# A change to a kernel

A Trainium2 kernel in raw Bass. Each change is traced through the code before it is run; then its result is given, and at the end why.

## The inputs

From the reference program:

~~~python
kernel_name = 'mk_gnn_resnorm_d4_gnn_r64_75c7e6'
~~~

The reference program's inputs, by name, type and shape:

~~~text
x: float32 [50000, 128]
src: int32 [12500]
dst: int32 [12500]
edge_weight: float32 [12500]
L0_gnn_W1: float32 [128, 128]
L0_gnn_b1: float32 [128]
L0_gnn_W2: float32 [256, 128]
L0_gnn_b2: float32 [128]
L0_gnn_W3: float32 [128, 128]
L0_gnn_b3: float32 [128]
L1_gnn_W_ih: float32 [512, 128]
L1_gnn_W_hh: float32 [512, 128]
L1_gnn_b_ih: float32 [512]
L1_gnn_b_hh: float32 [512]
L1_gnn_W1: float32 [128, 128]
L1_gnn_b1: float32 [128]
L1_gnn_W2: float32 [128, 128]
L1_gnn_b2: float32 [128]
L1_gnn_W3: float32 [128, 128]
L1_gnn_b3: float32 [128]
L2_gnn_W0: float32 [384, 128]
L2_gnn_b0: float32 [128]
L2_gnn_W1: float32 [384, 128]
L2_gnn_b1: float32 [128]
L2_gnn_W2: float32 [384, 128]
L2_gnn_b2: float32 [128]
L3_gnn_W1: float32 [128, 128]
L3_gnn_b1: float32 [128]
L3_gnn_W2: float32 [128, 128]
L3_gnn_b2: float32 [128]
~~~

## The kernel

This version passes the check below. Parts that the changes do not touch are left out, as marked.

~~~python
from contextlib import ExitStack
import numpy as np
import concourse.bass as bass
import concourse.mybir as mybir
F32 = mybir.dt.float32
BF16 = mybir.dt.bfloat16
I32 = mybir.dt.int32
U32 = mybir.dt.uint32
ALU = mybir.AluOpType
ACT = mybir.ActivationFunctionType
AX = mybir.AxisListType.X
P = 128
N = 50000
E = 12500
D = 128
BLK = 512
Q = BLK // P
NB = 25
EP = NB * BLK
T = EP // P
HI, LO = 98, 512
PAD = HI * LO - 1
DP = 125
DB = N // (DP * Q)
LA, LB, NA, NBL, TA, TB, LM, D0, DE, D1, D2, D3, LNS, LNDA, LNDB, XA, XB = range(17)
EPS = 1e-5
# ... lines 27 to 33 stand in the diff
 R_DINV1B, R_DINV3B, R_INVOUT, R_ENDD_SRC, R_ENDS_SRC, R_CNTD_SRC, R_POSS) = range(15)
RF = 16
(C_SAMED, C_W, C_D1A, C_D1B, C_D3A, C_D3B, C_INVOUT, C_SAMES, C_INVIN) = range(9)
CF = 9
class Steps:
    def __init__(self, sems, base, lanes):
        self.sems, self.base = sems, base
# ... lines 41 to 47 left out
    def after(self, name, c, i):
        eng, k = self.where[name, c]
        return self.sems[eng][c], i * len(self.order[eng, c]) + (self.base[eng][c] + k + 1)
    def did(self, name, c):
        eng, k = self.where[name, c]
        assert self.next[eng, c] % len(self.order[eng, c]) == k, (name, c)
        self.next[eng, c] += 1
        return self.sems[eng][c]
    def close(self, rounds):
        for (eng, c), names in self.order.items():
            self.base[eng][c] += rounds[c] * len(names)
class Arrivals:
    def __init__(self, sem, base=0):
        self.sem, self.base = sem, base
    def after(self, i, dmas=1):
        return self.sem, i * (16 * dmas) + (self.base + 16 * dmas)
    def close(self, n, dmas=1):
        self.base += 16 * dmas * n
class PairArrivals:
    def __init__(self, sems):
        self.sems, self.base = sems, [0, 0]
    def after(self, i, place, dmas=1):
        return self.sems[place], i * (8 * dmas) + (self.base[place] + (16 - 8 * place) * dmas)
    def close(self, n, dmas=1):
        for place in range(2):
            self.base[place] += 16 * dmas * ((n + 1 - place) // 2)
def build(nc, a, out, upto=99, dbg=None):
    ctx = ExitStack()
    with ctx:
        def sb(name, shape, dt=F32):
            return ctx.enter_context(nc.sbuf_tensor(name, shape, dt))
        def sem(name):
            return ctx.enter_context(nc.semaphore(name))
        def dram(name, shape, dt=F32):
# ... lines 82 to 90 left out
        tab_f0, tab_f1 = dram("tab_f0", [EP + P, D]), dram("tab_f1", [EP + P, D])
# ... lines 92 to 101 left out
        before = sb("before", [P, P])
        above = sb("above", [P, P])
        ones = sb("ones", [P, LO])
        mhalf = sb("mhalf", [P, LO])
# ... lines 106 to 110 left out
        W = {n: sb("w_" + n, [P, P]) for n in wnames}
# ... lines 112 to 114 left out
        IX = {n: sb("ix_" + n, [P, T], I32) for n in ["xa", "xb", "end_f", "end_bb", "end_ba", "dst_in_s", "out_a", "out_b"]}
        K = [ctx.enter_context(nc.psum_tensor(f"bank{k}", [P, BLK], F32)) for k in range(8)]
# ... lines 117 to 123 left out
        lane_sems = {e: {c: sem(f"{e}_{names_of[c]}") for c in cs} for e, cs in uses.items()}
        lane_base = {e: {c: PRIME for c in cs} for e, cs in uses.items()}
        arr = {n: {c: Arrivals(sem(f"{n}_arrived_{names_of[c]}")) for c in cs}
# ... lines 127 to 129 left out
        stored = {n: {c: Arrivals(sem(f"{n}_stored_{names_of[c]}")) for c in cs}
                  for n, cs in {"v": (LA, LB), "x": (LA, LB), "r": (LA, LB, LM, D3)}.items()}
# ... lines 132 to 134 left out
        s_pool, s_dve, s_pe, s_act = sem("pool_setup"), sem("dve_setup"), sem("pe_setup"), sem("act_setup")
        cnt = {"pool": 0, "dve": 0, "pe": 0, "act": 0}
        handle = {"pool": s_pool, "dve": s_dve, "pe": s_pe, "act": s_act}
        class Mark:
            def __init__(self, eng):
# ... lines 140 to 145 stand in the diff
        scans, carries = [0], [0]
        def per(cs, name, shape=(P, BLK), dt=F32):
            return {c: sb(f"{name}_{names_of[c]}", list(shape), dt) for c in cs}
        GI = [[per(AB, f"row_ids{m}_{b}", (P, Q), I32) for m in range(2)] for b in range(2)]
# ... lines 150 to 154 left out
        R = per((D0, D1, D2, D3), "out_rows")
        DX = per((D0, D1, D2), "dense_x")
        XR = sb("dense_rows", [P, BLK])
        H = sb("dense_h", [P, BLK])
        NORMED = (NA, NBL, D0, D1, D2, D3)
        ST = per(NORMED, "stats", (P, Q, 6))
        MV = per(NORMED, "mean_var", (P, Q, 2))
# ... lines 162 to 173 left out
        def transposes(dst, src, rows=P):
# ... lines 175 to 177 left out
        def to_rows(dst, src, rows=P):
            for q in range(Q):
                last = nc.tensor.transpose(dst[0:rows, q * D:(q + 1) * D], src[:, q * rows:(q + 1) * rows], ident[:])
            return last
# ... lines 182 to 186 left out
        LN_IN = lambda t: [("stats" + t, "dve"), ("aggr" + t, "dve"), ("eps" + t, "dve"), ("neg" + t, "dve"), ("norm" + t, "act")]
# ... lines 188 to 221 left out
        def ln_neg(dve, S, c, i, pp):
            g, o = in_group(c)
            nc.vector.scalar_tensor_tensor(NM[c][0:pp, :], MV[c][0:pp, :, 0], -1.0, RR[g][0:pp, o:o + Q], ALU.mult, ALU.mult).then_inc(S.did("neg", c), 1)
        def ln_norm(act, S, c, i, src, dst, pp):
            g, o = in_group(c)
            act.wait_ge(*S.after("neg", c, i))
            for q in range(Q):
                last = nc.scalar.activation(dst[0:pp, q * D:(q + 1) * D], src[0:pp, q * D:(q + 1) * D], ACT.Identity,
# ... lines 230 to 241 stand in the diff
                ln_neg(dve, S, c, i, pp)
        LSTM = [("gate_i", "pe"), ("sig_i", "act"), ("gate_g", "pe"), ("tanh_g", "act"), ("cell", "dve"),
                ("gate_o", "pe"), ("sig_o", "act"), ("tanh_c", "act"), ("h", "dve")]
# ... lines 245 to 248 left out
        def function(act, S, c, i, name, f, bias, src, dst, before_, w):
            for b in before_:
                act.wait_ge(*S.after(b, c, i))
            if bias is None:
                ins = nc.scalar.activation(dst[:, 0:w], src[:, 0:w], f)
            else:
                ins = nc.scalar.activation(dst[:, 0:w], src[:, 0:w], f, bias=B[bias][:])
            ins.then_inc(S.did(name, c), 1)
# ... lines 257 to 262 left out
        def gather(pool, S, c, i, j, free, streams, b=0, ahead=1):
# ... lines 264 to 281 left out
        PAIRS = NB // 2
        TURNS = {LA: NB - PAIRS, LB: PAIRS}
        def in_turns(eng, body):
            with eng.Fori(0, PAIRS) as i:
                body(i, (LA, LB))
            body(PAIRS, (LA,))
        def loads_and_stores(sp, load, store, finish):
            load(0, (LA, LB))
            with sp.Fori(0, PAIRS - 1) as i:
                load(i + 1, (LA, LB))
                store(i, (LA, LB))
            load(PAIRS, (LA,))
            store(PAIRS - 1, (LA, LB))
            store(PAIRS, (LA,))
            finish()
        def start_sums(dve):
            for m in range(2):
                last = nc.vector.memset(ZM[m][:, BLK - 1:BLK], 0.0)
            last.then_inc(sums_cleared, 1)
            scans[0] += 1
            dve.wait_ge(sums_cleared, scans[0])
        DENSE = {D0: LN_IN("") + [("lnB", "pe"), ("xf", "act")] + LSTM,
                 DE: [("r1", "pe"), ("ra1", "act"), ("y", "pe"), ("ya", "act"), ("z", "dve")],
# ... lines 305 to 311 stand in the diff
        zin = {D1: Z[DE], D2: Z[D1], D3: Z[D2]}
        def dense_pe(pe, S, i, part):
            if part == 0:
                pe.wait_ge(*S.after("z", D1, i - 1))
                pe.wait_ge(*S.after("va2", D2, i - 1))
                to_rows(KD[D2], zin[D2], DP).then_inc(S.did("lnT", D2), 1)
                pe.wait_ge(*S.after("h", D0, i - 1))
# ... lines 319 to 321 left out
                nc.tensor.matmul(KD[D1][:, 0:WD], W["W0x"][:], DX[D1][:, 0:WD], start=True, stop=True).then_inc(S.did("u0", D1), 1)
# ... lines 323 to 349 left out
        def dense_act(act, S, i, part):
# ... lines 351 to 372 left out
            if part == 7:
                ln_norm(act, S, D1, i, KD[D1], R[D1], DP)
                act.wait_ge(*stored["r"][D3].after(i - 1))
                ln_norm(act, S, D3, i, KD[D3], R[D3], DP)
                function(act, S, D1, i, "xf", ACT.Copy, None, KD[D1], DX[D1], ["lnB"], WD)
        def dense_dve(dve, S, i, part):
            if part == 0:
# ... lines 380 to 386 stand in the diff
                dve.wait_ge(*S.after("u2", D1, i))
                dve.wait_ge(*S.after("lnT", D2, i))
                nc.vector.scalar_tensor_tensor(Z[D1][:, 0:WD], KD[D1][:, 0:WD], B["L2_b2"][:, 0:1], DX[D1][:, 0:WD],
                                               ALU.add, ALU.add).then_inc(S.did("z", D1), 1)
# ... lines 391 to 397 stand in the diff
                dve.wait_ge(*S.after("va2", D2, i))
                dve.wait_ge(*S.after("lnT", D3, i))
                nc.vector.tensor_tensor(Z[D2][:, 0:WD], B2[D2][:, 0:WD], DX[D2][:, 0:WD], ALU.add).then_inc(S.did("z", D2), 1)
                dve.wait_ge(*S.after("r1", DE, i))
                hidden(dve, S, D0, i, B2[D0], H, WD)
        PARTS = range(8)
        def dense_load(sp, S, i, block_no):
            sp.wait_ge(*S.after("norm", D0, i - 1))
            sp.dma_start(XR[0:DP, :], x_in[block_no]).then_inc(arr["x"][D0].sem, 16)
# ... lines 407 to 440 stand in the diff
                dense_load(sp, S, 0, 0)
            for i in range(head):
                dense_load(sp, S, i + 1, i + 1)
                dense_store(sp, S, i, None)
# ... lines 445 to 450 left out
        def dense_close(S, rounds):
            S.close({c: rounds for c in DENSE})
            arr["x"][D0].close(rounds)
            stored["r"][D3].close(rounds)
        def setup():
            with ExitStack() as loc:
                def lb(name, shape, dt=F32):
                    return loc.enter_context(nc.sbuf_tensor(name, shape, dt))
# ... lines 459 to 462 left out
                cols = lb("cols", [P, 7, T])
# ... lines 464 to 469 left out
                with nc.Block() as block:
                    @block.gpsimd
                    def _(pool):
                        nc.gpsimd.iota(iota_i[:], pattern=[[1, LO]], base=0, channel_multiplier=0)
                        nc.gpsimd.iota(pidx_i[:], pattern=[[0, 1]], base=0, channel_multiplier=1).then_inc(s_pool, 1)
                        nc.gpsimd.memset(ones[:], 1.0).then_inc(s_pool, 1)
                        nc.gpsimd.memset(mhalf[:], -0.5).then_inc(s_pool, 1)
                        nc.gpsimd.memset(zero[:], 0.0).then_inc(s_pool, 1)
                        for e in ("pool", "gather"):
                            for c in uses[e]:
                                pool.sem_inc(lane_sems[e][c], PRIME)
# ... lines 481 to 568 left out
                    def _(pe):
# ... lines 570 to 586 left out
                        for k in range(3):
                            last = nc.tensor.matmul(K[6][:, k:k + 1], whT[:, k, :], zero[:, 0:1], start=True, stop=True)
# ... lines 589 to 592 left out
                    def _(act):
                        act.wait_ge(s_pe2, 1)
                        nc.scalar.activation(whT[:].rearrange("p a b -> p (a b)"), K[7][:, 0:3 * P], ACT.Copy).then_inc(s_act, 1)
                        for c in uses["act"]:
                            act.sem_inc(lane_sems["act"][c], PRIME)
                sort(cols, loc)
        def sort(cols, loc):
            def lb(name, shape, dt=F32):
                return loc.enter_context(nc.sbuf_tensor(name, shape, dt))
            oneh = [[lb(f"oneh{b}_{k}", [P, HI], BF16) for k in range(2)] for b in range(2)]
            onel = [[lb(f"onel{b}_{k}", [P, LO], BF16) for k in range(2)] for b in range(2)]
            onehf = [lb(f"onehf{b}", [P, HI]) for b in range(2)]
            onelw = [lb(f"onelw{b}", [P, LO]) for b in range(2)]
            hist = lb("hist", [HI, 3, LO])
            base = lb("base", [HI, 2, LO])
            rowtot = lb("rowtot", [HI, 2])
            rowbase = lb("rowbase", [HI, 2])
            nt = lb("nt", [HI, LO, NF])
            t1 = lb("t1", [HI, LO])
# ... lines 612 to 617 stand in the diff
                    with dve.Fori(0, T // 2) as i:
                        for b in range(2):
                            t = i * 2 + b
# ... lines 621 to 628 left out
                    for k in range(3):
                        last = nc.vector.tensor_copy(hist[:, k, :], K[k][0:HI, :])
                    last.then_inc(s_dve, 1)
                @block.tensor
                def _(pe):
                    for k in range(3):
                        last = nc.tensor.matmul(K[k][0:HI, :], zerob[:, 0:HI], zerob[:], start=True, stop=False)
# ... lines 636 to 643 left out
                    for k in range(3):
                        last = nc.tensor.matmul(K[k][0:HI, :], zerob[:, 0:HI], zerob[:], start=False, stop=True)
                    last.then_inc(hist_done, 1)
            d0 = 10
            with nc.Block() as block:
                @block.vector
                def _(dve):
                    n = [d0]
                    def link(ins):
                        n[0] += 1
                        ins.then_inc(s_dve, 1)
                        dve.wait_ge(s_dve, n[0])
# ... lines 656 to 658 left out
                    for k in range(2):
                        link(nc.vector.tensor_tensor_scan(t1[:], ones[0:HI, :], hist[:, k, :], rowbase[:, k:k + 1], ALU.mult, ALU.add))
                        nc.vector.tensor_tensor(base[:, k, :], t1[:], hist[:, k, :], ALU.subtract)
                        link(nc.vector.tensor_scalar(t2[:], hist[:, k, :], 1.0, None, ALU.min))
                        link(nc.vector.scalar_tensor_tensor(t3[:], t1[:], float(-1 - EP), t2[:], ALU.add, ALU.mult))
                        link(nc.vector.tensor_scalar(nt[:, :, N_ENDD + k], t3[:], float(EP), None, ALU.add))
                        link(nc.vector.tensor_scalar(t4[:], hist[:, k, :], 1.0, None, ALU.max))
# ... lines 666 to 693 stand in the diff
            pair = [dict(onehf=[lb(f"onehf_b{b}k{k}", [P, HI]) for k in range(2)], kbc=[lb(f"kbc_b{b}k{k}", [P, P]) for k in range(2)],
                         keys=lb(f"keys_b{b}", [P, 2, 1]), ohT=lb(f"ohT_b{b}", [HI, 2, P])) for b in range(2)]
            pick = [lb(f"pick{k}", [P, LO]) for k in range(2)]
            tie = [lb(f"tie{k}", [P, P]) for k in range(2)]
            acc = [lb(f"acc{k}", [P, 2]) for k in range(2)]
# ... lines 699 to 704 stand in the diff
                def body(i, more):
                    for u in range(RANK_TILES):
                        t = i * RANK_TILES + u
                        dense_part(i, 2 * u)
                        now(t, u % 2, lambda: ahead(t + 1, (u + 1) % 2) if more or u < RANK_TILES - 1 else None,
                            lambda: dense_part(i, 2 * u + 1))
# ... lines 711 to 714 left out
            with nc.Block() as block:
                @block.vector
                def _(dve):
                    def ahead(t, b):
# ... lines 719 to 726 left out
                        nc.vector.tensor_copy(pair[b]["keys"][:], cols[:, 0:2, bass.ds(t, 1)]).then_inc(S.did("hots", NA), 1)
                    def now(t, b, prepare, between):
                        dve.wait_ge(*S.after("hots", NA, t))
                        dve.wait_ge(*S.after("ohT", NA, t))
                        for k in range(2):
# ... lines 732 to 749 stand in the diff
                    def ahead(t, b):
                        pe.wait_ge(*S.after("hots", NA, t))
                        pe.wait_ge(*S.after("ohT", NA, t - 1))
                        for k in range(2):
                            pe.wait_ge(*S.after("tie", k, t - 1))
                        for k in range(2):
                            nc.tensor.transpose(keys_T[0:HI, 2 * k * P:(2 * k + 1) * P], pair[b]["onehf"][k][:], ident[:])
                            last = nc.tensor.transpose(keys_T[:, (2 * k + 1) * P:(2 * k + 2) * P], pair[b]["kbc"][k][:], ident[:])
                        last.then_inc(S.did("trans", NA), 1)
                    def now(t, b, prepare, between):
                        pe.wait_ge(*S.after("ohT", NA, t))
                        for k in range(2):
# ... lines 762 to 772 stand in the diff
                    def ahead(t, b):
                        act.wait_ge(*S.after("trans", NA, t))
                        for k in range(2):
                            act.wait_ge(*S.after("look", k, t - 2))
                        nc.scalar.activation(pair[b]["ohT"][:], keys_T[0:HI, :].rearrange("h (k m) -> h k m", k=2)[:, :, 0:P],
                                             ACT.Copy).then_inc(S.did("ohT", NA), 1)
                    def now(t, b, prepare, between):
# ... lines 780 to 830 stand in the diff
                    pool.sem_inc(copied, 1)
                    with pool.Fori(0, T // G) as r:
                        pool.wait_ge(copied, r * 3 + 1)
                        pool.sem_inc(pool_passed, 1)
                        nc.gpsimd.tensor_copy(idx_g[:], idx_i[:, 0:2, bass.ds(r * G, G)]).then_inc(copied, 1)
                        pool.wait_ge(copied, r * 3 + 2)
                        pool.sem_inc(pool_passed, 1)
# ... lines 838 to 846 left out
                        for dst, side, src in ((R_DINV1A, 0, N_DINV1), (R_DINV3A, 0, N_DINV3), (R_INVIN, 0, N_INVIN),
                                               (R_ENDD_DST, 0, N_ENDD), (R_ENDS_DST, 0, N_ENDS),
                                               (R_DINV1B, 1, N_DINV1), (R_DINV3B, 1, N_DINV3), (R_INVOUT, 1, N_INVOUT),
                                               (R_ENDD_SRC, 1, N_ENDD), (R_ENDS_SRC, 1, N_ENDS)):
                            nc.gpsimd.tensor_copy(view[:, :, dst:dst + 1], got[side][:, :, src:src + 1])
# ... lines 852 to 857 stand in the diff
                        nc.gpsimd.tensor_copy(idx_g[:], idx_i[:, 2:4, bass.ds(r * G, G)]).then_inc(copied, 1)
                        pool.wait_ge(copied, r + ((T // G) * 3 + 2))
                        pool.sem_inc(pool_passed, 1)
# ... lines 861 to 895 left out
                def _(pe):
                    pe.wait_ge(setup_dma.sem, SD + 16 + 32)
                    fields = [(rd_c, R_DST), (rd_c, R_W), (rd_c, R_DINV1A), (rd_c, R_DINV1B), (rd_c, R_DINV3A), (rd_c, R_DINV3B),
                              (rd_c, R_INVOUT), (rs_c, R_SRC), (rs_c, R_INVIN)]
                    for n, (src, f) in enumerate(fields):
                        last = nc.tensor.transpose(K[n // 4][0:T, (n % 4) * P:(n % 4 + 1) * P], src[:, :, f], ident[:])
                        if n % 4 == 3 or n == 8:
                            last.then_inc(rows_T, 1)
                @block.scalar
                def _(act):
                    for n in range(3):
                        w = 4 if n < 2 else 1
                        act.wait_ge(rows_T, n + 1)
                        nc.scalar.activation(sd_r[:, 4 * n:4 * n + w, :].rearrange("t a b -> t (a b)"), K[n][0:T, 0:w * P], ACT.Copy).then_inc(rows_done, 1)
                @block.gpsimd
                def _(pool):
                    nc.gpsimd.iota(e_pos_i[:], pattern=[[P, T]], base=0, channel_multiplier=1).then_inc(copied, 1)
# ... lines 913 to 915 left out
                    def link(ins):
                        n[0] += 1
                        ins.then_inc(lists_dve, 1)
                        dve.wait_ge(lists_dve, n[0])
# ... lines 920 to 946 left out
        whT = sb("whT", [P, 3, P])
        b3raw = sb("b3raw", [P, 1])
        sem_loads, loads2 = sem("edges_loaded"), sem("weights_loaded")
# ... lines 950 to 956 stand in the diff
        setup()
        if upto <= 0:
            return
# ... lines 960 to 967 left out
        ZM = [sb(f"sums{m}", [P, BLK]) for m in range(2)]
        OX, OV = per(AB, "out_x"), per(AB, "out_v")
        R.update(per((LA, LB, NA, NBL, LM), "out_rows"))
        V_IN = {c: (LV[c], sb(f"in_v1_{names_of[c]}", [P, BLK])) for c in AB}
# ... lines 972 to 976 left out
        def edge_stage(tab):
# ... lines 978 to 980 left out
            KK = [[K[4 * c + m] for m in range(4)] for c in range(2)]
            with nc.Block() as block:
                @block.gpsimd
                def _(pool):
                    def body(i, cs):
                        for c in cs:
                            gather(pool, S, c, i, i * 2 + c, "inT", [("xa", a["x"], G1[c], arr["g1"][c].sem), ("xb", a["x"], G2[c], arr["g2"][c].sem)])
                    in_turns(pool, body)
                @block.sync
                def _(sp):
                    def load(i, cs):
                        for c in cs:
                            sp.wait_ge(*S.after("scan", c, i - 1))
                            sp.dma_start(LT[c][:], bcast(C_SAMED, i * 2 + c)).then_inc(arr["same"][c].sem, 16)
# ... lines 995 to 1003 left out
                    def finish():
                        for c in AB:
                            for n in ("x", "v", "r"):
                                sp.wait_ge(*stored[n][c].after(TURNS[c] - 1))
# ... lines 1008 to 1050 left out
                def _(dve):
                    def body(i, cs):
# ... lines 1053 to 1070 left out
            S.close(TURNS)
            for c in AB:
                for n in ("g1", "g2"):
                    arr[n][c].close(TURNS[c], Q)
# ... lines 1075 to 1084 stand in the diff
                    def body(i, cs):
                        for c in cs:
                            gather(pool, S, c, i, i * 2 + c, "inT", [("dst_in_s", tab_u, G1[c], arr["g1"][c].sem)])
                    in_turns(pool, body)
                @block.sync
                def _(sp):
                    def load(i, cs):
                        for c in cs:
                            sp.wait_ge(*S.after("scan", c, i - 1))
                            sp.dma_start(LT[c][:], bcast(C_SAMES, i * 2 + c)).then_inc(arr["same"][c].sem, 16)
                            sp.dma_start(LS[c][:], bcast(C_INVIN, i * 2 + c)).then_inc(arr["s"][c].sem, 16)
                    def store(i, cs):
                        for c in cs:
                            sp.wait_ge(*S.after("rows", c, i))
                            sp.dma_start(rows_of(tab_b)[i * 2 + c], as_rows(R[c])).then_inc(stored["r"][c].sem, 16)
# ... lines 1100 to 1134 stand in the diff
                            dve.wait_ge(*arr["s"][c].after(i))
                            nc.vector.tensor_tensor(B1[c][:], KK[c][1][:], LS[c][:], ALU.mult).then_inc(S.did("scaled", c), 1)
                            dve.wait_ge(*S.after("scaled", c, i))
                            dve.wait_ge(*arr["same"][c].after(i))
                            if c == LB:
                                dve.wait_ge(*S.after("scan", LA, i))
                            else:
# ... lines 1142 to 1149 stand in the diff
                arr["same"][c].close(TURNS[c])
                arr["s"][c].close(TURNS[c])
                stored["r"][c].close(TURNS[c])
        def slot_stage(tab, weight=None, bias=None, relu=True, two_way=False, v_from="v", pre=None, post=None,
# ... lines 1154 to 1196 left out
            KA = {LA: KG, LB: KG if dense is not None else K[4]}
# ... lines 1198 to 1218 left out
            with nc.Block() as block:
# ... lines 1220 to 1242 left out
                def _(sp):
# ... lines 1244 to 1249 left out
                        sp.dma_start(as_rows(ROWS1[LA][odd]), rows_of(tab)[i]).then_inc(pairs["rows"][LA].sems[odd], 16)
# ... lines 1251 to 1256 left out
                                sp.dma_start(S_IN[c][odd][:], bcast(scale_row[c], i)).then_inc(pairs["s"][c].sems[odd], 16)
                    def load_scale(n, b):
                        for c in AB:
                            sp.wait_ge(*S.after("v", maker[c], n - 2))
# ... lines 1261 to 1266 stand in the diff
                    late_scale = bool(post and not pre)
                    def loads(i, odd):
                        if on(i, LA):
# ... lines 1270 to 1345 left out
                        def dense_part(part):
                            if dense_on(i):
                                dense_pe(pe, S, i, part)
# ... lines 1349 to 1369 left out
                            nc.tensor.matmul(KM[:], W[msg[0]][:], out_buf[:], start=True, stop=True).then_inc(S.did("msg", LM), 1)
# ... lines 1371 to 1434 left out
                        def dense_part(part):
                            if dense_on(i):
                                dense_act(act, S, i, part)
# ... lines 1438 to 1540 left out
                        def dense_part(part):
                            if dense_on(i):
                                dense_dve(dve, S, i, part)
# ... lines 1544 to 1625 left out
            if msg:
                carries[0] += NB
                pairs["same"][LM].close(NB)
                if msg[1] is not None:
                    pairs["s"][LM].close(NB)
                stored["r"][LM].close(NB)
# ... lines 1632 to 1649 stand in the diff
        ]
        for stage in PLAN[:upto]:
            stage()
# ... lines 1653 to 1665 left out
~~~

## The check

Each version is built for the chip and then run in the instruction-level simulator with its race detector on. The run must end, and the outputs must be finite and agree with the reference within bounds. A version can fail by a data race, a semaphore race, a deadlock, NaN or inf, wrong values, a read of memory that it has not written, or a refusal by the build. The simulator fills memory that was never written with NaN and refuses most reads of bytes that still belong to an earlier tile.

## Change 1, to the kernel above

~~~diff
--- before.py
+++ after.py
@@ -27,7 +27,10 @@
 PRIME = 64
 SKIP = 60000
 RANK_TILES = 4
-DENSE_RANK, DENSE_RECORDS = T // RANK_TILES, 25
+TURNS_BACK = 2
+LAG = 4
+DENSE_RANK, DENSE_BACK = T // RANK_TILES, NB // 2 // TURNS_BACK
+DENSE_RECORDS = DB + LAG - DENSE_RANK - 3 * DENSE_BACK - 2 * NB
 F_FULL, F_REST = E // P, E % P
 N_ENDD, N_ENDS, N_DINV1, N_DINV3, N_INVOUT, N_INVIN, N_CNTD, NF = 0, 1, 2, 3, 4, 5, 6, 8
 (R_DST, R_SRC, R_W, R_DINV1A, R_DINV3A, R_INVIN, R_ENDD_DST, R_ENDS_DST,
@@ -140,6 +143,7 @@
                 cnt[eng] += 1
                 self.sem, self.value = handle[eng], cnt[eng]
         pool_passed = sem("pool_passed")
+        sp_passed = sem("sp_passed")
         dve_passed = sem("dve_passed")
         sums_cleared, out_ids, carried = sem("sums_cleared"), sem("out_ids_ready"), sem("carried")
         out_dma = [sem(f"out_rows_written{k}") for k in range(2)]
@@ -230,12 +234,16 @@
                                             bias=NM[c][0:pp, q:q + 1], scale=RR[g][0:pp, o + q:o + q + 1])
             last.then_inc(S.did("norm", c), 1)
         def ln_group(dve, S, g, lanes_i, rows, pp):
+            ln_sums(dve, S, g, lanes_i, rows, pp)
+            ln_roots(dve, S, g, lanes_i, pp)
+        def ln_sums(dve, S, g, lanes_i, rows, pp):
             for c, i in lanes_i:
                 ln_stats(dve, S, c, i, "", rows[c], pp)
             for c, i in lanes_i:
                 ln_aggr(dve, S, c, i, "", pp)
             for c, i in lanes_i:
                 ln_eps(dve, S, c, i, "", pp)
+        def ln_roots(dve, S, g, lanes_i, pp):
             n = lanes_i[0][1]
             ln_root(dve, S, g, n, pp, [(c, "") for c, _ in lanes_i])
             for c, i in lanes_i:
@@ -305,7 +313,6 @@
                  D1: [("u0", "pe"), ("ua0", "act"), ("u1", "pe"), ("ua1", "act"), ("u2", "pe"), ("z", "dve")] + LN("") + [("lnB", "pe"), ("xf", "act")],
                  D2: LN("") + [("lnB", "pe"), ("xf", "act"), ("v1", "pe"), ("va1", "act"), ("v2", "pe"), ("va2", "act"), ("z", "dve")],
                  D3: LN(""), LNDA: ROOT, LNDB: ROOT}
-        LAG = 4
         x_in = a["x"].rearrange("(j p q) f -> j p (q f)", p=DP, q=Q)
         y_out = out.rearrange("(j p q) f -> j p (q f)", p=DP, q=Q)
         KD = {D0: K[4], DE: K[5], D3: K[5], D1: K[6], D2: K[7]}
@@ -380,7 +387,9 @@
                 dve.wait_ge(*arr["x"][D0].after(i))
                 dve.wait_ge(*S.after("norm", D0, i - 1))
                 dve.wait_ge(*S.after("norm", D2, i - 1))
-                ln_group(dve, S, LNDA, [(D0, i), (D2, i)], {D0: XR, D2: KD[D2]}, DP)
+                ln_sums(dve, S, LNDA, [(D0, i), (D2, i)], {D0: XR, D2: KD[D2]}, DP)
+            if part == 1:
+                ln_roots(dve, S, LNDA, [(D0, i), (D2, i)], DP)
             if part == 2:
                 dve.wait_ge(*S.after("ya", DE, i))
                 nc.vector.tensor_tensor(Z[DE][:, 0:WD], B1[DE][:, 0:WD], DX[D0][:, 0:WD], ALU.add).then_inc(S.did("z", DE), 1)
@@ -391,7 +400,9 @@
             if part == 3:
                 dve.wait_ge(*S.after("norm", D1, i - 1))
                 dve.wait_ge(*S.after("norm", D3, i - 1))
-                ln_group(dve, S, LNDB, [(D1, i), (D3, i)], {D1: KD[D1], D3: KD[D3]}, DP)
+                ln_sums(dve, S, LNDB, [(D1, i), (D3, i)], {D1: KD[D1], D3: KD[D3]}, DP)
+            if part == 4:
+                ln_roots(dve, S, LNDB, [(D1, i), (D3, i)], DP)
             if part == 5:
                 cell(dve, S, D0, i, B1[D0], B2[D0], WD)
             if part == 6:
@@ -407,34 +418,6 @@
         def dense_store(sp, S, i, block_no):
             sp.wait_ge(*S.after("norm", D3, i))
             sp.dma_start(no_block if block_no is None else y_out[block_no], R[D3][0:DP, :]).then_inc(stored["r"][D3].sem, 16)
-        def dense_drain(first):
-            S = Steps(lane_sems, lane_base, DENSE)
-            with nc.Block() as block:
-                @block.tensor
-                def _(pe):
-                    with pe.Fori(0, LAG) as i:
-                        for part in PARTS:
-                            dense_pe(pe, S, i, part)
-                @block.scalar
-                def _(act):
-                    with act.Fori(0, LAG) as i:
-                        for part in PARTS:
-                            dense_act(act, S, i, part)
-                @block.vector
-                def _(dve):
-                    with dve.Fori(0, LAG) as i:
-                        for part in PARTS:
-                            dense_dve(dve, S, i, part)
-                @block.sync
-                def _(sp):
-                    for i in range(LAG):
-                        if i + 1 < LAG:
-                            dense_load(sp, S, i + 1, DB - 1)
-                        dense_store(sp, S, i, first + i - LAG)
-                    sp.wait_ge(*stored["r"][D3].after(LAG - 1))
-            S.close({c: LAG for c in DENSE})
-            arr["x"][D0].close(LAG)
-            stored["r"][D3].close(LAG)
         def dense_sync(sp, S, first, rounds):
             head = LAG if first == 0 else 0
             if first == 0:
@@ -612,6 +595,8 @@
             t2 = lb("t2", [HI, LO])
             t3 = lb("t3", [HI, LO])
             t4 = lb("t4", [HI, LO])
+            degree, root, step = [lb(n, [HI, 2, LO]) for n in ("degree", "degree_root", "degree_step")]
+            bits = lb("degree_bits", [HI, 2, LO], I32)
             with nc.Block() as block:
                 @block.vector
                 def _(dve):
@@ -666,28 +651,27 @@
                         link(nc.vector.reciprocal(nt[:, :, N_INVIN if k == 0 else N_INVOUT], t4[:]))
                     nc.vector.tensor_copy(nt[:, :, N_CNTD], hist[:, 0, :])
                     nc.vector.tensor_scalar(nt[:, :, 7], hist[:, 0, :], 0.0, None, ALU.mult)
-                    link(nc.vector.tensor_scalar(t1[:], hist[:, 0, :], 1.0, None, ALU.add))
-                    link(nc.vector.tensor_scalar(t2[:], hist[:, 2, :], 1.0, None, ALU.add))
-                    link(nc.vector.tensor_scalar(t3[:], t2[:], 0.0, None, ALU.is_gt))
+                    link(nc.vector.tensor_scalar(degree[:, 0, :], hist[:, 0, :], 1.0, None, ALU.add))
+                    link(nc.vector.tensor_scalar(degree[:, 1, :], hist[:, 2, :], 1.0, None, ALU.add))
+                    link(nc.vector.tensor_scalar(t3[:], degree[:, 1, :], 0.0, None, ALU.is_gt))
                     link(nc.vector.tensor_scalar(t4[:], t3[:], -1.0, 1.0, ALU.mult, ALU.add))
-                    link(nc.vector.tensor_tensor(t2[:], t2[:], t3[:], ALU.mult))
-                    link(nc.vector.tensor_tensor(t2[:], t2[:], t4[:], ALU.add))
-                    dve.sem_inc(degrees_ready, 1)
-                    dve.wait_ge(s_pool, 6)
-                    nc.vector.tensor_copy(nt[:, :, N_DINV1], hist[:, 0, :])
-                    link(nc.vector.tensor_tensor(nt[:, :, N_DINV3], hist[:, 1, :], t3[:], ALU.mult))
-                @block.gpsimd
-                def _(pool):
-                    pool.wait_ge(degrees_ready, 1)
-                    nc.gpsimd.tensor_tensor(hist[:, 0, :], t1[:], mhalf[0:HI, :], ALU.pow).then_inc(s_pool, 1)
-                    nc.gpsimd.tensor_tensor(hist[:, 1, :], t2[:], mhalf[0:HI, :], ALU.pow).then_inc(s_pool, 1)
+                    link(nc.vector.tensor_tensor(degree[:, 1, :], degree[:, 1, :], t3[:], ALU.mult))
+                    link(nc.vector.tensor_tensor(degree[:, 1, :], degree[:, 1, :], t4[:], ALU.add))
+                    link(nc.vector.tensor_scalar(bits[:], degree[:].bitcast(I32), 1, None, ALU.arith_shift_right))
+                    link(nc.vector.tensor_scalar(root[:].bitcast(I32), bits[:], -1.0, float(0x5F3759DF), ALU.mult, ALU.add))
+                    for _ in range(3):
+                        link(nc.vector.scalar_tensor_tensor(step[:], root[:], -0.5, root[:], ALU.mult, ALU.mult))
+                        link(nc.vector.tensor_tensor(step[:], step[:], degree[:], ALU.mult))
+                        link(nc.vector.scalar_tensor_tensor(root[:], step[:], 1.5, root[:], ALU.add, ALU.mult))
+                    nc.vector.tensor_copy(nt[:, :, N_DINV1], root[:, 0, :])
+                    link(nc.vector.tensor_tensor(nt[:, :, N_DINV3], root[:, 1, :], t3[:], ALU.mult))
                 @block.tensor
                 def _(pe):
                     pe.wait_ge(s_dve, d0 + 1)
                     nc.tensor.matmul(K[3][0:HI, 0:2], above[0:HI, 0:HI], rowtot[:], start=True, stop=True).then_inc(s_pe, 1)
                 @block.sync
                 def _(sp):
-                    sp.wait_ge(s_dve, d0 + 2 + 2 * 6 + 7)
+                    sp.wait_ge(s_dve, d0 + 2 + 2 * 6 + 7 + 11)
                     sp.dma_start(node_tab.rearrange("(h l) f -> h (l f)", h=HI), nt[:].rearrange("h l f -> h (l f)")).then_inc(setup_dma.sem, 16)
                     sp.wait_ge(setup_dma.sem, SD + 16)
             pos = lb("pos", [P, 2, T])
@@ -699,6 +683,12 @@
             place = [("look", "pe"), ("outer", "pe"), ("tie", "dve"), ("base", "dve"), ("pick", "dve"), ("pos", "dve")]
             S = Steps(lane_sems, lane_base, {LA: place, LB: place, NA: [("hots", "dve"), ("trans", "pe"), ("ohT", "act")]})
             dense1 = Steps(lane_sems, lane_base, DENSE)
+            G = T // 10
+            idx_i = lb("idx_i", [P, 4, T], I32)
+            rec = lb("rec", [P, T, RF])
+            idx_g = lb("idx_g", [P, 2, G], I32)
+            got = [lb(f"got{k}", [P, G, NF]) for k in range(2)]
+            part = lb("part", [P, G, RF])
             keys_T, looked, outer = K[0], (K[1], K[2]), K[3]
             ROUNDS = T // RANK_TILES
             def tiles(eng, ahead, now, dense_part):
@@ -732,18 +722,24 @@
                             dve.wait_ge(*S.after("pos", k, t - 1))
                             nc.vector.scalar_tensor_tensor(tie[k][:], keys_T[:, (2 * k + 1) * P:(2 * k + 2) * P], pair[b]["keys"][:, k, :], before[:],
                                                            ALU.is_equal, ALU.mult, accum_out=acc[k][:, 0:1]).then_inc(S.did("tie", k), 1)
-                        prepare()
-                        between()
                         for k in range(2):
                             dve.wait_ge(*S.after("outer", k, t))
                             dve.wait_ge(*S.after("look", k, t))
                             nc.vector.tensor_tensor(base[:, k, :], base[:, k, :], outer[0:HI, :], ALU.add).then_inc(S.did("base", k), 1)
+                            if k == 0:
+                                prepare()
+                        between()
                         for k in range(2):
                             nc.vector.scalar_tensor_tensor(pick[k][:], looked[k][:], 1.0, onel[b][k][:], ALU.mult, ALU.mult,
                                                            accum_out=acc[k][:, 1:2]).then_inc(S.did("pick", k), 1)
                         for k in range(2):
                             dve.wait_ge(*S.after("pick", k, t))
                             nc.vector.tensor_tensor(pos[:, k, bass.ds(t, 1)], acc[k][:, 0:1], acc[k][:, 1:2], ALU.add).then_inc(S.did("pos", k), 1)
+                    nc.vector.tensor_copy(idx_i[:, 0:2, :], cols[:, 0:2, :]).then_inc(rec_ready, 1)
+                    nc.vector.tensor_copy(rec[:, :, R_DST], cols[:, 0, :])
+                    nc.vector.tensor_copy(rec[:, :, R_SRC], cols[:, 1, :])
+                    nc.vector.tensor_copy(rec[:, :, R_W], cols[:, 6, :])
+                    nc.vector.tensor_scalar(rec[:, :, 15], cols[:, 0, :], 0.0, None, ALU.mult)
                     tiles(dve, ahead, now, lambda i, part: dense_dve(dve, dense1, i, part))
                 @block.tensor
                 def _(pe):
@@ -762,11 +758,10 @@
                             pe.wait_ge(*S.after("base", k, t - 1))
                             pe.wait_ge(*S.after("pick", k, t - 1))
                             nc.tensor.matmul(looked[k][:], pair[b]["ohT"][:, k, :], base[:, k, :], start=True, stop=True).then_inc(S.did("look", k), 1)
-                        nc.tensor.matmul(outer[0:HI, :], oneh[b][0][:], onel[b][0][:], start=True, stop=True).then_inc(S.did("outer", 0), 1)
+                            pe.wait_ge(*(S.after("base", 0, t) if k else S.after("base", 1, t - 1)))
+                            nc.tensor.matmul(outer[0:HI, :], oneh[b][k][:], onel[b][k][:], start=True, stop=True).then_inc(S.did("outer", k), 1)
                         prepare()
                         between()
-                        pe.wait_ge(*S.after("base", 0, t))
-                        nc.tensor.matmul(outer[0:HI, :], oneh[b][1][:], onel[b][1][:], start=True, stop=True).then_inc(S.did("outer", 1), 1)
                     tiles(pe, ahead, now, lambda i, part: dense_pe(pe, dense1, i, part))
                 @block.scalar
                 def _(act):
@@ -780,51 +775,6 @@
                         prepare()
                         between()
                     tiles(act, ahead, now, lambda i, part: dense_act(act, dense1, i, part))
-                @block.sync
-                def _(sp):
-                    dense_sync(sp, dense1, 0, DENSE_RANK)
-            S.close({LA: T, LB: T, NA: T})
-            dense_close(dense1, DENSE_RANK)
-            records(cols, pos, loc)
-        def records(cols, pos, loc):
-            def lb(name, shape, dt=F32):
-                return loc.enter_context(nc.sbuf_tensor(name, shape, dt))
-            G = 10
-            idx_i = lb("idx_i", [P, 4, T], I32)
-            rec = lb("rec", [P, T, RF])
-            idx_g = lb("idx_g", [P, 2, G], I32)
-            got = [lb(f"got{k}", [P, G, NF]) for k in range(2)]
-            part = lb("part", [P, G, RF])
-            m0 = {"dve": d0 + 2 + 2 * 6 + 7 + 1, "pool": 6}
-            rd_c = lb("rd_c", [P, T, RF])
-            rs_c = lb("rs_c", [P, T, RF])
-            dense2 = Steps(lane_sems, lane_base, DENSE)
-            with nc.Block() as block:
-                @block.vector
-                def _(dve):
-                    nc.vector.tensor_copy(idx_i[:, 0:2, :], cols[:, 0:2, :])
-                    nc.vector.tensor_copy(idx_i[:, 2:4, :], pos[:])
-                    nc.vector.tensor_copy(rec[:, :, R_DST], cols[:, 0, :])
-                    nc.vector.tensor_copy(rec[:, :, R_SRC], cols[:, 1, :])
-                    nc.vector.tensor_copy(rec[:, :, R_W], cols[:, 6, :])
-                    nc.vector.tensor_copy(rec[:, :, R_POSS], pos[:, 1, :])
-                    nc.vector.tensor_scalar(rec[:, :, 15], pos[:, 1, :], 0.0, None, ALU.mult).then_inc(rec_ready, 1)
-                    with dve.Fori(0, DENSE_RECORDS) as i:
-                        for part in PARTS:
-                            dense_dve(dve, dense2, i, part)
-                @block.tensor
-                def _(pe):
-                    with pe.Fori(0, DENSE_RECORDS) as i:
-                        for part in PARTS:
-                            dense_pe(pe, dense2, i, part)
-                @block.scalar
-                def _(act):
-                    with act.Fori(0, DENSE_RECORDS) as i:
-                        for part in PARTS:
-                            dense_act(act, dense2, i, part)
-                @block.sync
-                def _(sp):
-                    dense_sync(sp, dense2, DENSE_RANK, DENSE_RECORDS)
                 @block.gpsimd
                 def _(pool):
                     pool.wait_ge(rec_ready, 1)
@@ -852,6 +802,44 @@
                         nc.gpsimd.tensor_copy(view[:, :, R_CNTD_SRC:R_CNTD_SRC + 1], got[1][:, :, N_CNTD:N_CNTD + 1]).then_inc(copied, 1)
                         pool.wait_ge(copied, r * 3 + 3)
                         pool.sem_inc(copied, 1)
+                @block.sync
+                def _(sp):
+                    dense_sync(sp, dense1, 0, DENSE_RANK)
+            S.close({LA: T, LB: T, NA: T})
+            dense_close(dense1, DENSE_RANK)
+            records(cols, pos, loc, (idx_i, rec, idx_g, part))
+        def records(cols, pos, loc, rec_bufs):
+            def lb(name, shape, dt=F32):
+                return loc.enter_context(nc.sbuf_tensor(name, shape, dt))
+            G = T // 10
+            idx_i, rec, idx_g, part = rec_bufs
+            rd_c = lb("rd_c", [P, T, RF])
+            rs_c = lb("rs_c", [P, T, RF])
+            dense2 = Steps(lane_sems, lane_base, DENSE)
+            with nc.Block() as block:
+                @block.vector
+                def _(dve):
+                    nc.vector.tensor_copy(idx_i[:, 2:4, :], pos[:])
+                    nc.vector.tensor_copy(rec[:, :, R_POSS], pos[:, 1, :]).then_inc(rec_ready, 1)
+                    with dve.Fori(0, DENSE_RECORDS) as i:
+                        for part in PARTS:
+                            dense_dve(dve, dense2, i, part)
+                @block.tensor
+                def _(pe):
+                    with pe.Fori(0, DENSE_RECORDS) as i:
+                        for part in PARTS:
+                            dense_pe(pe, dense2, i, part)
+                @block.scalar
+                def _(act):
+                    with act.Fori(0, DENSE_RECORDS) as i:
+                        for part in PARTS:
+                            dense_act(act, dense2, i, part)
+                @block.sync
+                def _(sp):
+                    dense_sync(sp, dense2, DENSE_RANK, DENSE_RECORDS)
+                @block.gpsimd
+                def _(pool):
+                    pool.wait_ge(rec_ready, 2)
                     pool.wait_ge(copied, (T // G) * 3 + 1)
                     with pool.Fori(0, T // G) as r:
                         nc.gpsimd.tensor_copy(part[:], rec[:, bass.ds(r * G, G), :])
@@ -950,7 +938,7 @@
         N_LOADS2 = 12 + 4 + 16 + 9
         s_pe2 = sem("whh_transposed")
         hist_done, onehots_ready = sem("hist_done"), sem("onehots_ready")
-        degrees_ready, rec_ready, copied = sem("degrees_ready"), sem("rec_ready"), sem("copied")
+        rec_ready, copied = sem("rec_ready"), sem("copied")
         rows_T, rows_done, same_done, lists_dve = sem("rows_T"), sem("rows_done"), sem("same_done"), sem("lists_dve")
         d0 = 10
         SD = 16 * (3 * P // 16 - 8 + 2)
@@ -1075,10 +1063,16 @@
                 arr["same"][c].close(TURNS[c])
                 for n in ("x", "v", "r"):
                     stored[n][c].close(TURNS[c])
-        def back_stage(wname):
+        def back_stage(wname, first):
             steps = [("ids", "gather"), ("inT", "pe"), ("in", "act"), ("msg", "pe"), ("scaled", "dve"), ("scan", "dve"), ("rowsT", "pe"), ("rows", "act")]
             S = Steps(lane_sems, lane_base, {LA: steps, LB: steps})
-            KK = [[K[4 * c + m] for m in range(4)] for c in range(2)]
+            KK = [[K[2 * c + m] for m in range(2)] for c in range(2)]
+            dense = Steps(lane_sems, lane_base, DENSE)
+            def beside(eng, body, dense_part):
+                with eng.Fori(0, DENSE_BACK) as d:
+                    for u in range(TURNS_BACK):
+                        body(d * TURNS_BACK + u, (LA, LB), lambda k: dense_part(d, 4 * u + k))
+                body(PAIRS, (LA,), lambda k: None)
             with nc.Block() as block:
                 @block.gpsimd
                 def _(pool):
@@ -1100,35 +1094,58 @@
                     def finish():
                         for c in AB:
                             sp.wait_ge(*stored["r"][c].after(TURNS[c] - 1))
-                    loads_and_stores(sp, load, store, finish)
+                    def turn(d, ints, block_no):
+                        last = ints and d == DENSE_BACK - 1
+                        for u in range(TURNS_BACK):
+                            load(d * TURNS_BACK + (u + 1), (LA,) if last and u == TURNS_BACK - 1 else (LA, LB))
+                            if u == 0:
+                                dense_load(sp, dense, d + 1, block_no)
+                            store(d * TURNS_BACK + u, (LA, LB))
+                        dense_store(sp, dense, d, d + (first - LAG))
+                    load(0, (LA, LB))
+                    turn(0, True, first + 1)
+                    with sp.Fori(1, DENSE_BACK - 1) as d:
+                        turn(d, False, d + (first + 1) if first + DENSE_BACK < DB else DB - 1)
+                    turn(DENSE_BACK - 1, True, min(first + DENSE_BACK, DB - 1))
+                    store(PAIRS, (LA,))
+                    sp.wait_ge(*stored["r"][D3].after(DENSE_BACK - 1))
+                    finish()
                 @block.tensor
                 def _(pe):
-                    def body(i, cs):
+                    def body(i, cs, dense_part):
+                        dense_part(0)
                         for c in cs:
                             pe.wait_ge(*arr["g1"][c].after(i, Q))
-                            pe.wait_ge(*S.after("in", c, i - 1))
+                            pe.wait_ge(*S.after("rows", c, i - 1))
                             transposes(KK[c][0], G1[c]).then_inc(S.did("inT", c), 1)
+                        dense_part(1)
                         for c in cs:
                             pe.wait_ge(*S.after("scaled", c, i - 1))
                             product(pe, S, c, i, "msg", wname, KK[c][1], LV[c], ["in"], BLK)
+                        dense_part(2)
                         for c in cs:
                             pe.wait_ge(*S.after("scan", c, i))
-                            pe.wait_ge(*S.after("rows", c, i - 1))
-                            to_rows(KK[c][2], ZM[c]).then_inc(S.did("rowsT", c), 1)
-                    in_turns(pe, body)
+                            to_rows(KK[c][0], ZM[c]).then_inc(S.did("rowsT", c), 1)
+                        dense_part(3)
+                    beside(pe, body, lambda d, part: dense_pe(pe, dense, d, part))
                 @block.scalar
                 def _(act):
-                    def body(i, cs):
+                    def body(i, cs, dense_part):
+                        dense_part(0)
                         for c in cs:
                             act.wait_ge(*S.after("msg", c, i - 1))
                             function(act, S, c, i, "in", ACT.Copy, None, KK[c][0], LV[c], ["inT"], BLK)
+                        dense_part(1)
+                        dense_part(2)
                         for c in cs:
                             act.wait_ge(*stored["r"][c].after(i - 1))
-                            function(act, S, c, i, "rows", ACT.Copy, None, KK[c][2], R[c], ["rowsT"], BLK)
-                    in_turns(act, body)
+                            function(act, S, c, i, "rows", ACT.Copy, None, KK[c][0], R[c], ["rowsT"], BLK)
+                        dense_part(3)
+                    beside(act, body, lambda d, part: dense_act(act, dense, d, part))
                 @block.vector
                 def _(dve):
-                    def body(i, cs):
+                    def body(i, cs, dense_part):
+                        dense_part(0)
                         for c in cs:
                             dve.wait_ge(*S.after("msg", c, i))
                             dve.wait_ge(*S.after("scan", c, i - 1))
@@ -1142,8 +1159,12 @@
                                 dve.wait_ge(*S.after("scan", LB, i - 1))
                             dve.wait_ge(*S.after("rowsT", c, i - 1))
                             nc.vector.tensor_tensor_scan(ZM[c][:], LT[c][:], B1[c][:], ZM[1 - c][:, BLK - 1:BLK], ALU.mult, ALU.add).then_inc(S.did("scan", c), 1)
+                        dense_part(1)
+                        dense_part(2)
+                        dense_part(3)
                     start_sums(dve)
-                    in_turns(dve, body)
+                    beside(dve, body, lambda d, part: dense_dve(dve, dense, d, part))
+            dense_close(dense, DENSE_BACK)
             S.close(TURNS)
             for c in AB:
                 arr["g1"][c].close(TURNS[c], Q)
@@ -1261,6 +1282,7 @@
                             sp.dma_start(S_IN[c][b][:], bcast(scale_row[c], n)).then_inc(pairs["s"][c].sems[b], 16)
                     def load_msg(n, b):
                         sp.wait_ge(*S.after("scan", LM, n - 2))
+                        sp.sem_inc(sp_passed, 1)
                         sp.dma_start(SAME[LM][b][:], bcast(C_SAMED, n)).then_inc(pairs["same"][LM].sems[b], 16)
                         if msg[1] is not None:
                             sp.dma_start(S_IN[LM][b][:], bcast(msg[1], n)).then_inc(pairs["s"][LM].sems[b], 16)
@@ -1632,18 +1654,19 @@
             if dense is not None:
                 arr["x"][D0].close(NB)
                 stored["r"][D3].close(NB)
-        NS = NB
+        d1 = DENSE_RANK + DENSE_RECORDS
+        d2 = d1 + DENSE_BACK + NB
+        d3 = d2 + DENSE_BACK + NB
         PLAN = [
             lambda: edge_stage(tab_f0),
             lambda: slot_stage(tab_f0, lstm=True, post=1, msg=("L1_W1", None, tab_f1)),
             lambda: slot_stage(tab_f1, "L1_W1", "L1_b1", pre=1, post=1, msg=("L1_W23", None, tab_f0)),
             lambda: slot_stage(tab_f0, "L1_W23", "L1_b23", pre=1, resid=True, rows_to=True, msg=("W0f", C_INVOUT, tab_f1)),
-            lambda: back_stage("W0b"),
-            lambda: slot_stage(tab_f1, "W0x", "L2_b0", two_way=True, v_from="x", rows_to=True, msg=("W1f", C_INVOUT, tab_f0), dense=2 * NS),
-            lambda: back_stage("W1b"),
-            lambda: slot_stage(tab_f0, "W1x", "L2_b1", two_way=True, rows_to=True, msg=("W2f", C_INVOUT, tab_f1), dense=3 * NS),
-            lambda: dense_drain(4 * NS),
-            lambda: back_stage("W2b"),
+            lambda: back_stage("W0b", d1),
+            lambda: slot_stage(tab_f1, "W0x", "L2_b0", two_way=True, v_from="x", rows_to=True, msg=("W1f", C_INVOUT, tab_f0), dense=d1 + DENSE_BACK),
+            lambda: back_stage("W1b", d2),
+            lambda: slot_stage(tab_f0, "W1x", "L2_b1", two_way=True, rows_to=True, msg=("W2f", C_INVOUT, tab_f1), dense=d2 + DENSE_BACK),
+            lambda: back_stage("W2b", d3),
             lambda: slot_stage(tab_f1, "W2x", "L2_b2", relu=False, two_way=True, resid=True, post=3, msg=("L3_W1", C_W, tab_f0)),
             lambda: slot_stage(tab_f0, "L3_W1", "L3_b1", pre=3, post=3, msg=("L3_W2", C_W, tab_f1)),
             lambda: slot_stage(tab_f1, "L3_W2", "L3_b2", pre=3, resid=True, final=True),
~~~

### Trace

1. Hunks in order.
 - Constants: `TURNS_BACK=2`, `LAG=4`, `DENSE_BACK`, and `DENSE_RECORDS` as a remainder.
 - New semaphore `sp_passed`; `degrees_ready` goes.
 - `ln_group` is split into `ln_sums` and `ln_roots`; dense DVE runs the roots in parts 1 and 4.
 - `dense_drain` is removed.
 - `degree`, `root`, `step` and `bits` are added; the GpSimd `pow` becomes a DVE Newton loop; the SP wait gains 11.
 - Ranking: `outer` per `k` is issued right after `look`; `prepare` and `between` move; the record gathers, on GpSimd before and after, move into the ranking block.
 - `back_stage` shrinks to banks K0–K3 and runs dense rounds beside its turns; `load_msg` gains an increment; PLAN has new offsets.

2. Round budget. T=12800/128=100, so `DENSE_RANK`=25. NB//2=12, so `DENSE_BACK`=6. DB=50000/500=100. `DENSE_RECORDS`=100+4-25-18-50=11. Then d1=36, the slot stage starts at 42, d2=36+6+25=67, the next slot stage at 73, d3=98, and 98+6=104=DB+LAG. The drain's four rounds are therefore absorbed.

3. Loads and stores of blocks. At first=36, `turn(0)` loads block 37 for round 1, the loop d=1..4 loads d+37 = 38..41, and the last turn loads min(42,99)=42, which the slot stage consumes as its first. At first=98: `turn(0)` loads 99, the loop takes `DB - 1` because 104<100 is false, and the last takes 99. Stores use d+94 = 94..99. Do any blocks go missing? Rounds 4..103 store 0..99, each once.

4. The last stage's `dense_load(sp, dense, 6, 99)` has no consumer. It waits for norm D0 of round 5, which does come, and the printed users of XR are dense code only, with no dense stage afterwards. It is wasted traffic that nothing reads or overwrites.

5. Back turns by hand. `load(0)`; turn d loads 2d+1 and 2d+2; at d=5, u=1 that is `load(12,(LA,))`. Stores cover 0..11 and then `store(12,(LA,))`. TURNS is 13 for LA and 12 for LB, so the counts agree with `S.close(TURNS)`. Each dense round calls parts 4u+k = 0..7 once, so the order assertion in `did` holds, and `dense_close(dense, 6)` matches.

6. PSUM in the back stage. `KK` gives LA K0,K1 and LB K2,K3; dense uses K4–K7. Bank 0 of a lane now holds both inT and rowsT. rowsT(i) waits scan(i), which follows scaled, msg and in(i), so the ACT read of inT has finished. inT(i+1) waits `S.after("rows", c, i - 1)`, the ACT read of rowsT. msg waits scaled(i-1). The Trainium skill's PSUM page says engines collide by bank and quadrant, even at different columns; here every pair of uses of a bank is separated by a semaphore.

7. Can the interleaved back stage lock up? SP in turn d waits norm(D0,d) before `store(2d)`. ACT's rows(2d+1) waits that store, but stands after dense part 6; printed part 7 normalises only D1 and D3. If D0's norm lies in parts 0..6, SP is released. PE reaches msg after dense parts 0 and 1, DVE reaches scan after part 0 only. A cycle would arise, for one, if PE part 0 or 1 (or 4 or 5), or ACT part 0 (or 4), waited on a DVE part of the same turn that follows scan. PE part 0 as printed waits z, va2 and h of round i-1, so its printed waits close. The bodies at 323-349 and 351-372 are left out; they decide the rest. On dataflow, PE's gates wait on ACT, and z of D2 comes in DVE part 3, a turn earlier than PE part 4.

8. Split layer norm. stats, aggr and eps stay ahead of neg per lane, so the engine order list is kept. Part 0 already waits norm D0 and D2 of i-1, and part 3 waits norm D1 and D3, so MV and RR are free before rewriting. ACT norms wait on neg by semaphore, which merely arrives one part later.

9. Degree root. Link count: the old tail had six links plus one, 7. The new one has six, plus bits and root, plus 3×3, plus one: 18 = 7+11. The SP wait `d0 + 2 + 2 * 6 + 7 + 11` is exact, so `nt` is complete before the DMA. Each Newton operation waits its predecessor, as the skill's VectorE page requires for same-engine reads.

10. Is the seed sound? The shift runs on int32 into int32. The multiply-add is fp32, so a value near 1.6e9 is rounded by up to about 64 units, a tiny part of a 2^23 binade. The seed is about 3.4% off; three Newton steps give roughly 2e-3, 5e-6 and then fp32 noise. Degrees that fail `is_gt` are set to 1 and masked through t3, so no NaN arises. hist is no longer overwritten, and N_CNTD still reads it.

11. Ranking, tile t. PE: look0, wait base(1,t-1), outer0, look1, wait base(0,t), outer1. DVE: tie, base0 (needs outer0 and look0), prepare, base1 (needs outer1 and look1), between, pick, pos. PE needs only base0 for outer1, which DVE gives before prepare. PE's prepare follows outer1 and waits hots(t+1), given by DVE's prepare. For t=0 the -1 waits are met by the primed base. outer in K3 is overwritten only after base0's read (k=1) or base1's of t-1 (k=0). Per-lane order look, outer remains. pick after between delays look(t+1), but between needs dense parts that PE and ACT issue before their own now(t+1).

12. Record gather in the ranking block. DVE writes `idx_i[:, 0:2]` with rec_ready 1; GpSimd reads it after that wait. node_tab was completed in the earlier block by `sp.wait_ge(setup_dma.sem, SD + 16)`. GpSimd fills other fields; the DVE writes of R_DST, R_SRC, R_W and 15 are different columns of rec, so they share no bytes if `view` is a view of rec (its definition is left out). `idx_i[:, 2:4]` and R_POSS come in records before rec_ready 2, which the scatter loop waits for; `copied` reaches 31 = 10×3+1 from the first loop.

13. Names. `got` and `m0` are no longer in records; the printed remainder uses neither. G is 10 in both places. The `part` loop variables are local to their functions.

14. Space. Four [HI,2,LO] tensors of 4 KiB add 16 KiB per partition; the record buffers shared `loc` before, so they add nothing at the peak. A total cannot be formed from the printed lines. `sp_passed` replaces `degrees_ready` in number, and no printed line waits on it.

15. Weighing. No printed line yields a fault. What remains is a cycle in unseen dense parts, the unseen SBUF total, and a strict reading of the interleaved rec columns. The riskiest new access is rowsT into the bank that held inT, closed by `pe.wait_ge(*S.after("scan", c, i))` and `pe.wait_ge(*S.after("rows", c, i - 1))`. The forecast is that it passes.

Verdict before the run: it passes the check (chance of passing: 74 in 100).

### Result

The version failed with a semaphore race.

~~~text
SemaphoreRace: The program ends on core 0 but no engine of the core is ordered after these semaphore increments. Wait for each on core 0 before the program ends (a plain Pool drain also waits for Pool's own DMAs):
  semaphore $149 x_arrived_dense_lstm: SP (I-13164) (incremented it to 1680)
~~~

## Trying a fix

SP's last increment of `x_arrived_dense_lstm`, to 1680, is ordered before no engine at the program's end. The value is 105 loads of 16. The plan has 25 + 11 + 6 + 25 + 6 + 25 + 6 = 104 dense rounds, and every round also loads for the next one after the first load of block 0. In `back_stage("W2b", d3)`, first is 98, so `turn(DENSE_BACK - 1, True, min(first + DENSE_BACK, DB - 1))` loads block 99 for a round 104 that no stage runs. Step 4 saw the missing consumer but called the load harmless. The change replaced `dense_drain`, whose `if i + 1 < LAG:` skipped that load. The repair has to omit the load only when `first + DENSE_BACK` reaches `DB + LAG`; the other two back stages must keep theirs, because the following slot stage consumes it. A wait would only preserve useless traffic.

~~~diff
--- before.py
+++ after.py
@@ -1099,5 +1099,5 @@
                         for u in range(TURNS_BACK):
                             load(d * TURNS_BACK + (u + 1), (LA,) if last and u == TURNS_BACK - 1 else (LA, LB))
-                            if u == 0:
+                            if u == 0 and block_no is not None:
                                 dense_load(sp, dense, d + 1, block_no)
                             store(d * TURNS_BACK + u, (LA, LB))
@@ -1107,5 +1107,5 @@
                     with sp.Fori(1, DENSE_BACK - 1) as d:
                         turn(d, False, d + (first + 1) if first + DENSE_BACK < DB else DB - 1)
-                    turn(DENSE_BACK - 1, True, min(first + DENSE_BACK, DB - 1))
+                    turn(DENSE_BACK - 1, True, min(first + DENSE_BACK, DB - 1) if first + DENSE_BACK < DB + LAG else None)
                     store(PAIRS, (LA,))
                     sp.wait_ge(*stored["r"][D3].after(DENSE_BACK - 1))
~~~

The last back stage now issues no load for round 104, so 104 loads reach 1664 and DVE waits for each of them. At first 36 and 67 the sums are 42 and 73, so their handover loads remain. `dense_close` still counts six rounds, and no space is added. The remaining risk is a value error or another unfinished DMA that the end check hid; the message names only this one. Chance of passing: 91 in 100.

The patched version passed the check.

The run confirms that dropping the load for round 104 clears the message and that no other fault is reported; the patched version was not run on a chip. The patch cures the fault, since the unawaited increment no longer exists. It gives up no overlap and no part of the change. That every round, those of the slot stages included, loads one ahead rests partly on left-out lines, though 105 loads fit the message.

## Why change 1 failed

The rule is the one that the message states: some engine of the core must be ordered after each DMA's semaphore increment before the program ends. The only printed wait on this DMA's semaphore is DVE's `dve.wait_ge(*arr["x"][D0].after(i))`, and it serves only rounds that run. SP's closing waits in the last back stage, `finish()` included, are on `stored`. Before the change, `dense_drain` both guarded its loads and was the last dense stage.

On a chip the surplus copy fills `XR`, which no printed later stage reads, with three slot stages still to run. Outputs are likely unharmed (not run).

The trace in hindsight. Step 4 found the very load and asked only whether its own wait is met and about the bytes of `XR`; it assumed without checking that the completion increment of the DMA needed no waiter. The step should have followed `.then_inc(arr["x"][D0].sem, 16)` in `dense_load` to its waits.

Step 3 listed 99 for the last turn and counted the stores, but did not count loads against rounds. Step 2 said the drain's rounds were absorbed without noting that the drain's guard went with them. Step 15 then left the load out of its weighing, and its "No printed line yields a fault" is false: the printed last `turn` of `back_stage("W2b", d3)` issues the load that no round awaits. The recounts in steps 9 and 12 (18 links, 31 for `copied`) hold.

Step 7 has a false line: z of D2 does not come in DVE part 3, because its `tensor_tensor` into `Z[D2]` stands under `if part == 6:` of `dense_dve`, so within one dense round it falls in the same turn as PE part 4, not a turn earlier. The patched version passes with that order unchanged, so the slip hid no lock-up.

To carry over. To carry over: when a prefetching loop becomes the last stage that fills its buffer, count DMA increments against waits over the whole program; a surplus load into a dead buffer still fails this check if no engine is ordered after its semaphore increment before the end.
